# A change to a kernel

A Trainium2 kernel in raw Bass. Each change is traced through the code before it is run; then its result is given, and at the end why.

## The inputs

From the reference program:

~~~python
kernel_name = 'mk_seq_postln_d2_jaxref_r8_8f329f'
~~~

The reference program's inputs, by name, type and shape:

~~~text
L0_attn_x: float32 [2, 1024, 256]
L0_attn_w_qkv: float32 [256, 768]
L0_attn_w_out: float32 [256, 256]
L0_attn_ln_scale: float32 [16]
L0_attn_ln_bias: float32 [16]
L0_ffn_gate_w: float32 [2, 256]
L0_ffn_w_gate: float32 [2, 1024, 256]
L0_ffn_w_up: float32 [2, 1024, 256]
L0_ffn_w_down: float32 [2, 256, 1024]
L1_attn_Wq: float32 [256, 256]
L1_attn_bq: float32 [256]
L1_attn_Wk: float32 [256, 256]
L1_attn_bk: float32 [256]
L1_attn_Wv: float32 [256, 256]
L1_attn_bv: float32 [256]
L1_attn_Wo: float32 [256, 256]
L1_attn_bo: float32 [256]
L1_ffn_gate_w: float32 [256, 32]
L1_ffn_wg: float32 [32, 256, 96]
L1_ffn_wu: float32 [32, 256, 96]
L1_ffn_wd: float32 [32, 96, 256]
L1_ffn_sg: float32 [256, 192]
L1_ffn_su: float32 [256, 192]
L1_ffn_sd: float32 [192, 256]
~~~

## The kernel

This version passes the check below. Parts that the changes do not touch are left out, as marked.

~~~python
from contextlib import ExitStack
from itertools import count, zip_longest
import numpy as np
import concourse.bass as bass
from concourse import mybir
F32 = mybir.dt.float32
F32R = mybir.dt.float32r
BF16 = mybir.dt.bfloat16
ALU = mybir.AluOpType
ACT = mybir.ActivationFunctionType
X_AXIS = mybir.AxisListType.X
XY_AXES = mybir.AxisListType.XY
P = 128
BATCH, SEQ, CH = 2, 1024, 256
TILES = SEQ // P
HALF = TILES // 2
ALL_TILES = BATCH * TILES
KB = CH // P
BANK = 512
QCH = 512
EPS = 1e-5
WEIGHTS_AHEAD = 2
# ... lines 23 to 26 left out
class Signal:
    def __init__(self, sem, engine, step=1):
        self.sem, self.engine, self.step, self.at, self.sent = sem, engine, step, {}, 0
# ... lines 30 to 33 left out
    def by(self, *name):
        self.sent += self.step
        assert self.at[name] == self.sent, name
        return self.sem
class Queue:
    def __init__(self, eng):
        self.eng, self.reached = eng, {}
    def wait_ge(self, signal, *name):
        value = signal.at[name]
        if self.reached.get(signal.sem, 0) < value:
            self.eng.wait_ge(signal.sem, value)
# ... lines 45 to 54 stand in the diff
class Attention:
    def __init__(self, layer, heads, softmax, buf):
        self.layer, self.heads, self.softmax = layer, heads, softmax
        self.d = d = CH // heads
        self.rows = 32 if softmax else 64
        self.group = P // self.rows
        self.groups = heads // self.group
        self.quads = heads // 4
# ... lines 63 to 73 left out
        self.xt_hi = self.xt[:, 0:KB * SEQ].rearrange("p (k n) -> p k n", k=KB)
        self.xt_lo = self.xt[:, KB * SEQ:].rearrange("p (k n) -> p k n", k=KB)
        self.q_rows = buf("q_rows", [P, 2, TILES * P], F32R)
# ... lines 77 to 92 stand in the diff
        return slice(h % self.group * self.rows, (h % self.group + 1) * self.rows)
    def pieces(self, rows, slot):
        return rows[:, slot, :].rearrange("p (t h f) -> p t h f", t=TILES, h=self.group)
class Experts:
    def __init__(self, layer, groups, n_experts, buf):
        self.layer, self.groups, self.n = layer, groups, n_experts
        T = BATCH * SEQ
        E = n_experts
        self.xt_hi = buf("fxt_hi", [P, KB, T], F32R)
        self.xt_lo = buf("fxt_lo", [P, KB, T], F32R)
        self.parts = {n: (buf(f"{n}_hi", [P, 2, 1024], F32R), buf(f"{n}_lo", [P, 2, 1024], F32R))
                      for n in ("gate", "up", "down")}
# ... lines 105 to 129 left out
    def weights(self, name, n, j, k, slot):
        f0, width, tiles, kind = self.groups[n]
        at = k * width * tiles + j * width
        return tuple(p[:, slot, at:at + width] for p in self.parts[name])
OUT = 6 * BANK
ROUTER_BANKS = (2 * BANK, 5 * BANK)
MAX_PLANS = {
# ... lines 137 to 140 left out
    5: (((5, 2, 6, 0),), 8),
    6: (((6, 3, 7, 0),), 8),
    7: (((7, 4, 8, 0),), 8),
# ... lines 144 to 150 stand in the diff
def first_query(c, key):
    return max(key - 4 * c, 0) * P
def cut_places(A, g, t0, t1, which, half, slot):
    rows, slot = (A.q_rows, slot) if which == 0 else (A.k_rows, 0)
# ... lines 155 to 159 left out
def products(pe, dst, lhs, rhs, last=True):
# ... lines 161 to 163 left out
    for i, (a, c) in enumerate(terms):
        inst = pe.matmul(dst, a, c, start=i == 0, stop=last and i == len(terms) - 1)
# ... lines 166 to 168 left out
def build_program(nc, ins, out):
    ctx = ExitStack()
    with ctx:
        def sb(name, shape, dt=F32, stack=ctx):
            return stack.enter_context(nc.sbuf_tensor(name, shape, dt))
        def signal(name, engine, step=1):
            return Signal(ctx.enter_context(nc.semaphore(name)), engine, step)
        psum = ctx.enter_context(nc.psum_tensor("psum", [P, 8 * BANK], F32))
        def pair_of_banks(slot, n=1024):
            return psum[:, slot * 1024:slot * 1024 + n]
# ... lines 179 to 215 left out
        scored = signal("scored", "PE")
# ... lines 217 to 226 left out
        dve_set = signal("dve_set", "DVE")
        dve_cut = signal("dve_cut", "DVE")
        rotating = signal("rotating", "DVE")
        max_known = signal("max_known", "DVE")
# ... lines 231 to 241 left out
        def walk(work_of):
            latest = {}
            def do(unit, **what):
                if unit in work_of:
                    work_of[unit](**what)
            def mark(sig, *name):
                latest[sig.engine] = sig.event(*name)
                return latest[sig.engine]
            def fence():
# ... lines 251 to 256 stand in the diff
            def plan_to_channels(name, tiles, hi, lo, ready, free):
                slot, slot_free = pairs.take()
                mark(turned, *name)
# ... lines 260 to 262 left out
                do("to_channels", name=name, tiles=tiles, hi=hi, lo=lo, ready=ready, free=free, slot=slot,
                   slot_free=slot_free)
# ... lines 265 to 281 left out
            def plan_attention(A, start):
                L, poly = A.layer, not A.softmax
# ... lines 284 to 299 left out
                if L == 0:
                    for name in ("bias0", "bias1", "pick"):
                        loading(name)
                    for i in range(7):
# ... lines 304 to 313 stand in the diff
                        part()
                def x_to_channels(b, c, free):
                    cols = slice(c * 512, (c + 1) * 512)
                    return plan_to_channels(("x", L, b, c), [x[:, b * TILES + 4 * c + i, :] for i in range(4)],
                                            A.xt_hi[:, :, cols], A.xt_lo[:, :, cols], x_ready[2 * b + c], free)
                for b in range(BATCH):
                    before = before_next if b else start
                    xt_done = [first_chunk if b else x_to_channels(b, 0, before), x_to_channels(b, 1, before)]
                    qk_done, u_free = [()] * TILES, {}
                    def project(t):
                        slot, slot_free = pairs.take()
# ... lines 325 to 363 left out
                    def cut_parts(g, t0=0, t1=TILES, hurry=False):
# ... lines 365 to 369 left out
                        def step(which, half):
                            waits = (*qk_done[t0:t1], *rows_clear, *free,
# ... lines 372 to 384 left out
                            do("cut", A=A, g=g, t0=t0, t1=t1, hurry=hurry, which=which, half=half, slot=slot, name=name,
                               waits=waits)
# ... lines 387 to 390 left out
                    def turn(g, t0=0, t1=TILES):
                        slot, _, done = group[g]
                        if t0 == 0:
                            q_slot, q_free = qt_ring[0].take()
                            qt_at[g] = (q_slot, q_free, [])
                        q_slot, q_free, q_ready = qt_at[g]
                        if t0 == 0:
                            kt_at[g] = (*kt_ring.take(), [])
                        k_slot, k_free, k_ready = kt_at[g]
                        halves = range(t0 // 4, t1 // 4)
                        q_pair, q_pair_free = pairs.take()
                        mark(turned, "q", L, b, g, t0)
                        q_out = mark(act_copied, "qt", L, b, g, t0)
                        pairs.give(q_pair, q_out)
                        q_ready.append(q_out)
                        k_pair, k_pair_free = pairs.take()
                        k_gone = mark(turned, "k", L, b, g, t0)
                        if poly and t1 == TILES:
                            q_ring.give(slot, k_gone)
                        k_out = mark(act_copied, "kt", L, b, g, t0)
                        pairs.give(k_pair, k_out)
                        k_ready.append(k_out)
                        do("turn", A=A, b=b, g=g, t0=t0, t1=t1, slot=slot, done=done, q_slot=q_slot, q_free=q_free,
                           q_pair=q_pair, q_pair_free=q_pair_free, k_pair=k_pair, k_pair_free=k_pair_free,
                           k_slot=k_slot, k_free=k_free, before=before)
                        for half in halves:
# ... lines 417 to 437 stand in the diff
                        mark(pool_cut, "max", b, g, half, 0)
                        max_done["cut", g] = mark(pool_cut, "max", b, g, half)
                        do("cut_max", A=A, b=b, g=g, half=half, slot=group[g][0], known=max_done[g])
                    def turn_max(g, half):
                        slot = group[g][0]
                        pair, pair_free = pairs.take()
                        gone = mark(turned, "max", b, g, half)
                        if half:
                            q_ring.give(slot, gone)
                        else:
                            qt_at["max", g] = (*qt_ring[1].take(), [])
                        q_slot, q_free, q_ready = qt_at["max", g]
                        q_out = mark(act_copied, "max", b, g, half)
                        pairs.give(pair, q_out)
                        q_ready.append(q_out)
                        do("turn_max", A=A, b=b, g=g, half=half, slot=slot, pair=pair, pair_free=pair_free, q_slot=q_slot,
                           q_free=q_free, before=before)
# ... lines 455 to 461 stand in the diff
                        if closes:
                            if c == 0:
                                o_turn[quad] = (*oc_ring.take(), [])
# ... lines 465 to 474 stand in the diff
                        for h0 in (0, 2):
                            slot, slot_free = pairs.take()
                            if A.softmax:
                                q_slot, _, q_ready = qt_at["max", quad]
                                q_slot, q_ready, g = 2 + q_slot, (q_ready[c],), quad
                            else:
                                g = 2 * quad + h0 // 2
                                q_slot, _, q_ready = qt_at[g]
                            k_slot, _, k_ready = kt_at[g]
# ... lines 484 to 486 left out
                            on_pool = c == 1 and step == 3 and h0 == 0
                            if poly:
                                done = mark(pool_raised if on_pool else raised, L, b, quad, c, step, h0)
                            ready.append(done)
# ... lines 491 to 500 stand in the diff
                                masked = mark(pool_raised, L, b, quad, c, step, "masked", key)
# ... lines 502 to 508 stand in the diff
                            weigh()
                        oc, _, o_ready = o_turn[quad]
                        pair, pair_free = pairs.take()
# ... lines 512 to 521 left out
                    def turn_out(c, ready):
                        cols = slice(c * 512, (c + 1) * 512)
# ... lines 524 to 526 left out
                    def project_out(c):
                        slot, slot_free = pairs.take()
# ... lines 529 to 562 left out
                    else:
                        for g in (0, 1):
                            cut(g, HALF, TILES, hurry=True)
                            turn(g, HALF, TILES)
                    for quad in range(A.quads):
# ... lines 568 to 594 stand in the diff
                                for n in range(4):
                                    between.append((at + 0.8 * n, lambda g=g, n=n, parts=parts: (
                                        parts.extend(cut_parts(g) if n == 0 else []), parts[n]())))
                                between.append((at + 3.75, lambda g=g: turn(g)))
                        if quad == A.quads - 1:
                            half_done = []
                            between.append((5.5, lambda q=quad: half_done.append(normalize(q, 0, HALF))))
                            between.append((7, lambda: turn_out(0, half_done[0])))
# ... lines 603 to 609 stand in the diff
                                next(half_steps, None)
                        for _, what in between:
                            what()
                    while due:
# ... lines 614 to 624 left out
            def plan_experts(F, start):
# ... lines 626 to 631 left out
                def weight_parts(n):
# ... lines 633 to 638 left out
                    def cut(i, name, low):
# ... lines 640 to 644 left out
                        do("cut_weights", F=F, n=n, i=i, name=name, low=low, slot=box["slot"],
                           waits=(box["in"], *box["free"], *start))
# ... lines 647 to 650 left out
                xt_done = []
                for c in range(4):
                    cols = slice(c * 512, (c + 1) * 512)
# ... lines 654 to 660 stand in the diff
                comb_done, coef_ready, picks_ready = [], [], []
                if E != 2:
                    mark(dve_set, "score", L)
                    mark(dve_set, "comb", L)
# ... lines 665 to 668 left out
                def logits_parts():
# ... lines 670 to 678 left out
                    do("turn_logits", F=F, waits=(*read[0], *read[1]), start=start)
# ... lines 680 to 689 left out
                def routing_many():
# ... lines 691 to 714 left out
                    for c in range(4):
                        mark(turned, "comb", L, c)
                        done = mark(act_copied, L, "comb", c)
                        do("turn_comb", F=F, c=c, waits=(comb_done[c - 2],) if c > 1 else free)
# ... lines 719 to 804 left out
        def _(sync):
# ... lines 806 to 845 left out
            def bring_weights(F, n, free):
                f0, width, tiles, _ = F.groups[n]
                cols = width * tiles
# ... lines 849 to 864 left out
            walk(dict(begin=begin, attention_setup=attention_setup, bias_setup=bias_setup, router_setup=router_setup,
                     picks_setup=picks_setup, bring_weights=bring_weights, store=store))
            q.wait_ge(stored, ALL_TILES // 4 - 1)
# ... lines 868 to 873 stand in the diff
                return inst
            def to_channels(name, tiles, ready, slot, slot_free, **_):
                q.wait_ge(*ident_in)
                for e in (*ready, *slot_free):
# ... lines 878 to 880 left out
            def project(A, b, t, slot, slot_free, xt_done, w_ready, **_):
                cols = slice(t * P, (t + 1) * P)
                base = slot * 1024
# ... lines 884 to 887 left out
                for k in range(KB):
                    for a, w in ((A.xt_hi, A.w_hi), (A.xt_hi, A.w_lo), (A.xt_lo, A.w_hi)):
# ... lines 890 to 892 left out
                        inst = pe.matmul(psum[:, base + 512:base + 768], a[:, k, cols], w[:, k, 512:768],
                                         start=opens, stop=closes)
                if A.softmax:
                    q.wait_ge(pool_set, "bias", 6)
                    pe.matmul(psum[:, base:base + 512], ones[:], bias_rows[:, 0:512], start=False, stop=True)
                    inst = pe.matmul(psum[:, base + 512:base + 768], ones[:], bias_rows[:, 512:768],
                                     start=False, stop=True)
                inst.then_inc(projected.by(A.layer, b, t), 1)
            def turn(A, b, g, t0, t1, slot, done, q_pair, q_pair_free, k_pair, k_pair_free, **_):
                tiles = range(t0, t1)
                for e in (*done[0], *q_pair_free):
                    q.wait_ge(*e)
                transposes(pair_of_banks(q_pair), [A.q_rows[:, slot, t * P:(t + 1) * P].bitcast(F32) for t in tiles]
                           ).then_inc(turned.by("q", A.layer, b, g, t0), 1)
                for e in (*done[1], *k_pair_free):
# ... lines 908 to 929 stand in the diff
                inst.then_inc(max_scored.by(b, g, plan, h0), 1)
            def turn_max(A, b, g, half, slot, pair, pair_free, **_):
                q.wait_ge(pool_cut, "max", b, g, half)
                for e in pair_free:
                    q.wait_ge(*e)
# ... lines 935 to 941 stand in the diff
                masked = A.softmax and keys[0][0] >= 4 * c
                for n, (key, at) in enumerate(keys):
                    q0 = first_query(c, key)
                    early = max(0, q0 + 2 * P - QCH) if not masked else 0
                    for h in (h0, h0 + 1):
                        base = slot * 1024 + (h - h0) * 512 + at
                        rows = A.head_rows(h)
# ... lines 949 to 954 stand in the diff
                        bank = psum[:, slot * 1024 + (h - h0) * 512:slot * 1024 + (h - h0 + 1) * 512]
# ... lines 956 to 964 stand in the diff
                for n, (key, at) in enumerate(steps[step][0]):
                    q0 = first_query(c, key)
                    for h in range(4):
                        col = (4 * quad + h) * (A.d + 1)
                        inst = pe.matmul(psum[32 * h:32 * h + 32, bank + q0:bank + QCH], A.v[:, key, col:col + 32],
                                         A.probs[:, slot, h, at:at + QCH - q0], start=step == 0,
                                         stop=step == len(steps) - 1)
                inst.then_inc(weighed.by(A.layer, b, quad, c, step), 1)
# ... lines 973 to 977 left out
            def project_out(A, b, c, slot, slot_free, turned_out, wo_ready, **_):
                base = slot * 1024
# ... lines 980 to 990 left out
                inst.then_inc(projected.by(A.layer, b, "out", c), 1)
# ... lines 992 to 1001 left out
            def turn_logits(F, waits, **_):
                E = F.n
                for e in waits:
# ... lines 1005 to 1008 left out
                inst.then_inc(turned.by(F.layer, "logits"), 1)
            def turn_comb(F, c, waits):
                bank = (2 + 3 * (c % 2)) * BANK
                q.wait_ge(routed, F.layer, "share", 4)
                for e in waits:
# ... lines 1014 to 1035 left out
            def down(F, n, c, j, slot, w_slot, w_ready, first, last, out_free, **_):
# ... lines 1037 to 1041 left out
                for a, w in ((F.hid_hi, w_hi), (F.hid_hi, w_lo), (F.hid_lo, w_hi)):
                    q.wait_ge(*((act_cut if a is F.hid_hi else pool_cut), F.layer, n, c, j))
# ... lines 1044 to 1047 left out
                inst.then_inc(downed.by(F.layer, n, c, j), 1)
# ... lines 1049 to 1052 left out
        def _(act):
# ... lines 1054 to 1063 left out
            def to_channels(name, hi, free, slot, **_):
# ... lines 1065 to 1067 left out
                copy(hi, pair_of_banks(slot).rearrange("p (k n) -> p k n", k=KB)).then_inc(act_cut.by(*name), 1)
# ... lines 1069 to 1086 left out
            def cut(A, g, t0, t1, hurry, which, half, slot, name, waits):
# ... lines 1088 to 1090 left out
                for e in waits:
# ... lines 1092 to 1096 left out
            def turn(A, b, g, t0, t1, q_slot, q_free, q_pair, k_pair, k_slot, k_free, before, **_):
                cols, n = slice(t0 * P, t1 * P), (t1 - t0) * P
                q.wait_ge(turned, "q", A.layer, b, g, t0)
                for e in (*q_free, *before):
                    q.wait_ge(*e)
                copy(A.qt[:, q_slot, cols], pair_of_banks(q_pair, n)).then_inc(act_copied.by("qt", A.layer, b, g, t0), 1)
                q.wait_ge(turned, "k", A.layer, b, g, t0)
                for e in k_free:
                    q.wait_ge(*e)
                copy(A.kt[:, k_slot, cols], pair_of_banks(k_pair, n)).then_inc(act_copied.by("kt", A.layer, b, g, t0), 1)
            def turn_max(A, b, g, half, pair, q_slot, q_free, before, **_):
                q.wait_ge(turned, "max", b, g, half)
                for e in (*q_free, *before):
                    q.wait_ge(*e)
                copy(A.qt[:, 2 + q_slot, half * 512:(half + 1) * 512], pair_of_banks(pair, 512)
                     ).then_inc(act_copied.by("max", b, g, half), 1)
            def scores(A, b, quad, c, step, h0, p_slot, p_free, slot, qk_done, **_):
                view, dst = scored_view(A, c, step, h0, p_slot, slot)
                q.wait_ge(scored, A.layer, b, quad, c, step, h0)
                for e in (*p_free, *qk_done):
                    q.wait_ge(*e)
                act.activation(dst, view, ACT.Exp if A.softmax else ACT.Square
                               ).then_inc(exped.by(A.layer, b, quad, c, step, h0), 1)
            def weigh(A, b, quad, c, step, closes, oc, oc_free, **_):
                if not closes:
                    return
# ... lines 1123 to 1129 stand in the diff
                t0, t1 = 4 * g, 4 * g + 4
                q.wait_ge(normed, *names[2])
                act.activation(ln_sd[:, t0:t1], ln_sd[:, t0:t1], ACT.Sqrt).then_inc(rooted.by(*names[2]), 1)
# ... lines 1133 to 1140 left out
            def logits(F, c, start, **_):
                base = ROUTER_BANKS[c % 2]
# ... lines 1143 to 1147 left out
            def route_two(F):
                q.wait_ge(routed, F.layer, "before exp", 1)
# ... lines 1150 to 1173 left out
        def _(dve):
            q = Queue(dve)
            def begin():
# ... lines 1177 to 1179 left out
                dve.tensor_copy(later_bf[:], later[:]).then_inc(dve_set.by("masks"), 1)
            def attention_setup(A, start, **_):
# ... lines 1182 to 1186 left out
                if A.softmax:
                    q.wait_ge(pool_set, "k", L)
                    dve.memset(A.pieces(A.k_rows, 0)[:, :, :, 3 * A.d:3 * A.d + 2].bitcast(F32), 1.0
                               ).then_inc(dve_set.by("k", L), 1)
# ... lines 1191 to 1261 left out
            def cut(A, g, t0, t1, hurry, which, half, slot, name, waits):
# ... lines 1263 to 1268 left out
                                      ).then_inc(dve_cut.by(*name, 1), 1)
                elif A.softmax and which == 0:
                    for e in waits:
# ... lines 1272 to 1306 stand in the diff
                q.wait_ge(exped, A.layer, b, quad, c, step, h0)
                dve.tensor_tensor(dst, dst, dst, ALU.mult).then_inc(raised.by(A.layer, b, quad, c, step, h0), 1)
            def normalize(A, b, quad, t0, t1, pair, before, **_):
# ... lines 1310 to 1320 left out
            def project_out(A, b, c, slot, x_before, **_):
# ... lines 1322 to 1326 left out
                dve.tensor_tensor(xs, pair_of_banks(slot), xs, ALU.add).then_inc(added.by(A.layer, g), 1)
            def norm_moments(g, names, ready):
# ... lines 1329 to 1333 left out
                inst.then_inc(normed.by(*names[0]), 1)
# ... lines 1335 to 1337 left out
                inst.then_inc(normed.by(*names[1]), 1)
# ... lines 1339 to 1341 left out
            def norm_scale(g, names):
# ... lines 1343 to 1349 left out
                inst.then_inc(normed.by(*names[4]), 1)
            def picks_setup(F, start):
                for e in start:
                    q.wait_ge(*e)
                dve.memset(F.score[:], -1.0).then_inc(dve_set.by("score", F.layer), 1)
                dve.memset(F.comb_rows[:].bitcast(F32), 0.0).then_inc(dve_set.by("comb", F.layer), 1)
            def turn_logits(F, start, **_):
                E = F.n
# ... lines 1358 to 1362 left out
            def route_two(F):
                L, E = F.layer, F.n
                wide = [P, ALL_TILES, E]
                q.wait_ge(routed, L, "logits")
                dve.tensor_tensor(F.top[:], F.logits[:, :, 0], F.logits[:, :, 1], ALU.max
                                  ).then_inc(routed.by(L, "before exp", 0), 1)
                q.wait_ge(routed, L, "before exp", 0)
                dve.tensor_tensor(F.prob[:], F.logits[:], F.top[:].unsqueeze(2).to_broadcast(wide), ALU.subtract
                                  ).then_inc(routed.by(L, "before exp", 1), 1)
# ... lines 1372 to 1387 left out
            def route_score(F):
# ... lines 1389 to 1392 left out
                q.wait_ge(dve_set, "score", L)
                dve.reciprocal(F.score[:, :, 0:F.n], F.logits[:]).then_inc(routed.by(L, "score"), 1)
            def route_best(F, half):
# ... lines 1396 to 1398 left out
                inst.then_inc(routed.by(F.layer, "best", half), 1)
            def route_rest(F, half):
# ... lines 1401 to 1407 left out
                inst.then_inc(routed.by(L, "rest", half), 1)
            def route_pick(F):
                L, E = F.layer, F.n
# ... lines 1411 to 1416 left out
                dve.tensor_reduce(F.tot[:], F.comb[:], X_AXIS, ALU.add).then_inc(routed.by(L, "pick", 2), 1)
            def route_share(F):
                L, E = F.layer, F.n
# ... lines 1420 to 1428 left out
                q.wait_ge(dve_set, "comb", L)
# ... lines 1430 to 1473 left out
        def _(pool):
# ... lines 1475 to 1491 left out
            def bias_setup():
                def step(i, inst):
                    inst.then_inc(pool_set.by("bias", i), 1)
# ... lines 1495 to 1524 left out
            def cut(A, g, t0, t1, hurry, which, half, slot, name, waits):
# ... lines 1526 to 1528 left out
                for e in waits:
# ... lines 1530 to 1543 left out
            def cut_max(A, b, g, half, slot, known):
                t0, t1 = half * 4, half * 4 + 4
                nm = A.neg_max[:, g % 2, 0, t0:t1, :].unsqueeze(3)
                at = A.pieces(A.q_rows, slot)[:, t0:t1, :, 3 * A.d:3 * A.d + 1]
                at_lo = A.pieces(A.q_rows, slot)[:, t0:t1, :, 3 * A.d + 1:3 * A.d + 2]
                q.wait_ge(*known)
                copy(at, nm).then_inc(pool_cut.by("max", b, g, half, 0), 1)
                q.wait_ge(pool_cut, "max", b, g, half, 0)
                pool.tensor_tensor(at_lo, nm, at.bitcast(F32), ALU.subtract).then_inc(pool_cut.by("max", b, g, half), 1)
                q.wait_ge(pool_cut, "max", b, g, half)
            def scores(A, b, quad, c, step, h0, p_slot, slot, on_pool, **_):
                if A.softmax or not on_pool:
                    return
                view, dst = scored_view(A, c, step, h0, p_slot, slot)
                q.wait_ge(exped, A.layer, b, quad, c, step, h0)
                pool.tensor_tensor(dst, dst, dst, ALU.mult).then_inc(pool_raised.by(A.layer, b, quad, c, step, h0), 1)
                q.wait_ge(pool_raised, A.layer, b, quad, c, step, h0)
# ... lines 1561 to 1606 left out
    both = [np.stack([t * scale, t], 1).astype(np.float32) for t in (cos, sin)]
# ... lines 1608 to 1662 left out
~~~

## The check

Each version is built for the chip and then run in the instruction-level simulator with its race detector on. The run must end, and the outputs must be finite and agree with the reference within bounds. A version can fail by a data race, a semaphore race, a deadlock, NaN or inf, wrong values, a read of memory that it has not written, or a refusal by the build. The simulator fills memory that was never written with NaN and refuses most reads of bytes that still belong to an earlier tile.

## Change 1, to the kernel above

~~~diff
--- before.py
+++ after.py
@@ -45,10 +45,10 @@
             self.reached[signal.sem] = value
 class Ring:
     def __init__(self, n):
-        self.free, self.at = [()] * n, 0
+        self.free, self.at, self.n = [()] * n, 0, n
     def take(self):
         slot = self.at
-        self.at = (self.at + 1) % len(self.free)
+        self.at = (self.at + 1) % self.n
         return slot, self.free[slot]
     def give(self, slot, *events):
         self.free[slot] = events
@@ -77,16 +77,18 @@
         self.k_rows = buf("k_rows", [P, 1, TILES * P], F32R)
         self.qt = buf("qt", [P, 4, SEQ], F32R)
         self.kt = buf("kt", [P, 4, SEQ], F32R)
-        self.probs = buf("probs", [P, WEIGHTS_AHEAD + 2, 4, QCH])
+        self.probs = buf("probs", [P, WEIGHTS_AHEAD + 3, 4, QCH])
         self.o_cols = buf("o_cols", [P, 2, SEQ])
         self.ao = buf("ao", [P, TILES, CH])
         self.o_rcp = buf("o_rcp", [P, 2, TILES, 4])
         if softmax:
-            self.neg_max = buf("neg_max", [P, 3, 2, TILES, 4])
+            self.neg_max = buf("neg_max", [P, 2, 2, TILES, 4])
         else:
             self.qk_scale = buf("qk_scale", [P, d])
             self.qk_bias = buf("qk_bias", [P, d])
             self.mom = self.o_cols[:, 1, 0:ROTATING * 8 * heads].rearrange("p (u m g) -> p u m g", u=ROTATING, m=4)
+    def out_bank(self, c):
+        return (7 if self.softmax else 6 + c) * BANK
     def rotated(self, u, which):
         return self.probs[:, u // 2, 2 * (u % 2) + which, :]
     def head_rows(self, h):
@@ -144,7 +146,9 @@
     8: (((7, 0, 4, 0),), 0),
     9: (((4, 0, 2, 0), (6, 0, 3, 1)), 0),
 }
-FIRST_PLANS, LATER_PLANS = (3, 0, 1), (4, 5, 6, 7, 8, 9)
+FIRST_PLANS, LATER_PLANS = (3, 0, 1), (8, 9, 4, 5, 6, 7)
+PLAN_OF_STEP = (3, 0, 1, 8, 9, None, 4, 5, 6, 7)
+MAX_BANK = 4
 def key_steps(c):
     d = 4 * c
     return [([(key, 0)], QCH) for key in range(d + 1)] + [([(d + 3, 3 * P), (d + 1, 0)], QCH), ([(d + 2, 0)], 2 * P)]
@@ -251,6 +255,7 @@
                 return tuple(latest.values())
             norm_count = count()
             pairs = Ring(3)
+            singles = Ring(3)
             o_free = [(), ()]
             x_ready = [()] * (ALL_TILES // 4)
             stage_free = [()]
@@ -304,10 +309,15 @@
                         done = mark(pool_set, "bias", i)
                     do("bias_setup")
                     stage_free[0] = (wo_ready, done)
-                q_ring, probs_ring, oc_ring = Ring(2), Ring(WEIGHTS_AHEAD + 2), Ring(2)
+                q_ring, probs_ring, oc_ring = Ring(2), Ring(WEIGHTS_AHEAD + 3), Ring(2)
                 kt_ring = Ring(4)
                 qt_ring = (Ring(2), Ring(2)) if A.softmax else (Ring(4),)
                 k_turned = [(), ()]
+                if A.softmax:
+                    pairs.n, pairs.at = 2, 0
+                    for slot, free in enumerate((pairs.free[2], pairs.free[2], (*o_free[0], *o_free[1]))):
+                        singles.give(slot, *free)
+                    o_free[1] = o_free[0] = (*o_free[0], *o_free[1])
                 norms_due = []
                 def norm():
                     for part in plan_norm(norms_due.pop(0)):
@@ -417,21 +427,23 @@
                             k_turned[half] = (k_gone,)
                     max_done = {}
                     def max_units(plans=FIRST_PLANS + LATER_PLANS):
-                        return [(plan, h0) for plan in plans for h0 in (0, 2)]
-                    def max_unit(g, unit):
-                        plan, h0 = unit
-                        slot, slot_free = pairs.take()
+                        return [(plan, h0) for plan in plans for h0 in (2, 0)]
+                    def max_places(g, plan, h0):
                         q_slot, _, q_ready = qt_at[g]
                         k_slot, _, k_ready = kt_at[g]
+                        cut_before = (max_done["cut", g - 2],) if ("cut", g - 2) in max_done else ()
+                        taken = [singles.take() for _ in range(2)]
                         gone = mark(max_scored, b, g, plan, h0)
-                        known = mark(max_known, b, g, plan, h0)
-                        pairs.give(slot, known)
-                        cut_before = (max_done["cut", g - 2],) if ("cut", g - 2) in max_done else ()
-                        do("max_unit", A=A, b=b, g=g, plan=plan, h0=h0, slot=slot, q_slot=q_slot, k_slot=k_slot,
-                           waits=(*slot_free, *q_ready, *k_ready, *cut_before), before=before)
-                        if unit == (LATER_PLANS[-1], 2):
+                        for i, (slot, _) in enumerate(taken):
+                            max_done[g] = mark(max_known, b, g, plan, h0 + i)
+                            singles.give(slot, max_done[g])
+                        if (plan, h0) == (LATER_PLANS[-1], 0):
                             qt_ring[0].give(q_slot, gone)
-                        max_done[g] = known
+                        return dict(g=g, plan=plan, h0=h0, banks=tuple(MAX_BANK + slot for slot, _ in taken),
+                                    free=tuple(free for _, free in taken), q_slot=q_slot, k_slot=k_slot,
+                                    rows_ready=(*q_ready, *k_ready, *cut_before))
+                    def max_unit(g, unit):
+                        do("max_unit", A=A, b=b, before=before, maxima=max_places(g, *unit))
                     def cut_max(g, half):
                         if half:
                             max_done[g] = mark(max_known, b, g, "both")
@@ -455,7 +467,8 @@
                     due, o_turn = [], {}
                     def weigh():
                         quad, c, step, slot, ready = due.pop(0)
-                        bank_free = o_free[c] if step == 0 else ()
+                        bank = 0 if A.softmax else c
+                        bank_free = o_free[bank] if step == 0 else ()
                         done = mark(weighed, L, b, quad, c, step)
                         probs_ring.give(slot, done)
                         closes, oc, oc_free = step == len(key_steps(c)) - 1, None, ()
@@ -465,10 +478,13 @@
                             oc, oc_free = o_turn[quad][0:2]
                             o_out = mark(act_copied, "o", L, b, quad, c)
                             o_turn[quad][2].append(o_out)
-                            o_free[c] = (o_out,)
+                            o_free[bank] = (o_out,)
                         do("weigh", A=A, b=b, quad=quad, c=c, step=step, slot=slot,
                            waits=(*ready, *bank_free), closes=closes, oc=oc, oc_free=oc_free)
-                    def weights(quad, c, step):
+                    def weigh_due():
+                        while due and len(due) >= WEIGHTS_AHEAD + (A.softmax and due[0][2] == 0):
+                            weigh()
+                    def weights(quad, c, step, maxima=((), ())):
                         keys, w = key_steps(c)[step]
                         p_slot, p_free = probs_ring.take()
                         ready = []
@@ -491,10 +507,16 @@
                             if c == 1 and step == len(key_steps(c)) - 1 and (poly or h0):
                                 kt_ring.give(k_slot, gone)
                                 qt_ring[-1].give(q_slot % 2 if A.softmax else q_slot, gone)
+                            units = maxima[h0 // 2]
                             do("scores", A=A, b=b, quad=quad, c=c, step=step, h0=h0, p_slot=p_slot, p_free=p_free,
                                slot=slot, slot_free=slot_free, q_slot=q_slot, k_slot=k_slot,
-                               rows_ready=(*q_ready, *k_ready), qk_done=tuple(qk_done), on_pool=on_pool)
+                               rows_ready=(*q_ready, *k_ready), qk_done=tuple(qk_done), on_pool=on_pool,
+                               before=before, maxima=max_places(*units[0]) if units else None)
+                            for unit in units[1:]:
+                                max_unit(unit[0], unit[1:])
                             if h0 == 0:
+                                if A.softmax:
+                                    weigh_due()
                                 yield
                         if keys[0][0] >= 4 * c and poly:
                             for key, _ in keys:
@@ -502,7 +524,7 @@
                             do("mask_weights", A=A, b=b, quad=quad, c=c, step=step, p_slot=p_slot, ready=tuple(ready))
                             ready = [masked]
                         due.append((quad, c, step, p_slot, tuple(ready)))
-                        if len(due) > WEIGHTS_AHEAD:
+                        if poly and len(due) > WEIGHTS_AHEAD:
                             weigh()
                     def normalize(quad, t0=0, t1=TILES):
                         while due and due[0][0] == quad and due[0][1] * 4 < t1:
@@ -568,27 +590,27 @@
                         between = [(4, norm)] if norms_due and quad < 2 else []
                         if quad:
                             between.append((2.5, lambda q=quad - 1: normalize(q)))
+                        beside = [[] for _ in range(2 * len(PLAN_OF_STEP))]
                         if A.softmax:
-                            begin = 0 if quad else 2.5
-                            if not quad:
-                                units = max_units(LATER_PLANS)
-                                for n, unit in enumerate(units):
-                                    between.append((n * begin / len(units), lambda unit=unit: max_unit(0, unit)))
+                            if quad:
+                                for n, plan in enumerate(PLAN_OF_STEP):
+                                    if plan is not None and quad + 1 < A.quads:
+                                        for half in range(2):
+                                            beside[2 * n + half].append((quad + 1, plan, 2 - 2 * half))
+                            else:
+                                for n, unit in enumerate(max_units(LATER_PLANS)):
+                                    beside[n // 2].append((0, *unit))
+                                for n, unit in enumerate(max_units()):
+                                    beside[6 + (n // 2 if n < 8 else n - 4)].append((1, *unit))
                                 between.append((1.5, lambda: turn(1)))
-                            between.append((begin, lambda q=quad: cut_max(q, 1)))
-                            between.append((2.5 if quad else 3, lambda q=quad: turn_max(q, 1)))
+                            between.append((0 if quad else 2.8, lambda q=quad: cut_max(q, 1)))
+                            between.append((2 if quad else 2.9, lambda q=quad: turn_max(q, 1)))
                             if quad + 2 < A.quads:
                                 between.append((3.5, lambda q=quad + 2: cut(q)))
-                                between.append((7.5, lambda q=quad + 2: turn(q)))
+                                between.append((7, lambda q=quad + 2: turn(q)))
                             if quad + 1 < A.quads:
-                                units = max_units()
-                                for n, unit in enumerate(units):
-                                    between.append((0.25 + begin + n * (9.5 - begin) / len(units),
-                                                    lambda q=quad + 1, unit=unit: max_unit(q, unit)))
-                                    if unit == (FIRST_PLANS[-1], 2):
-                                        between.append((0.25 + begin + (n + 0.5) * (9.5 - begin) / len(units),
-                                                        lambda q=quad + 1: cut_max(q, 0)))
-                                between.append((8.5, lambda q=quad + 1: turn_max(q, 0)))
+                                between.append((2.8 if quad else 5, lambda q=quad + 1: cut_max(q, 0)))
+                                between.append((5 if quad else 8, lambda q=quad + 1: turn_max(q, 0)))
                         elif quad + 1 < A.quads:
                             for g, at in ((2 * quad + 2, 0), (2 * quad + 3, 3.5)):
                                 parts = []
@@ -603,7 +625,7 @@
                             between.append((8.5, lambda: project_out(0)))
                         between.sort(key=lambda p: p[0])
                         for n, (c, step) in enumerate((c, step) for c in range(SEQ // QCH) for step in range(len(key_steps(c)))):
-                            half_steps = weights(quad, c, step)
+                            half_steps = weights(quad, c, step, beside[2 * n:2 * n + 2])
                             for at in (n, n + 0.5) if A.softmax else (n, n):
                                 while between and between[0][0] <= at:
                                     between.pop(0)[1]()
@@ -654,7 +676,8 @@
                     xt_done.append(plan_to_channels(("fx", L, c), [x[:, 4 * c + i, :] for i in range(4)],
                                                     F.xt_hi[:, :, cols], F.xt_lo[:, :, cols], x_ready[c], start))
                 banks = Ring(2)
-                all_pairs = tuple(e for free in pairs.free for e in free)
+                pairs.n, pairs.at = 3, 0
+                all_pairs = tuple(e for free in (*pairs.free, *singles.free) for e in free)
                 for slot in range(2):
                     banks.give(slot, *all_pairs)
                 out_free = [tuple(e for free in o_free for e in free) + all_pairs]
@@ -868,6 +891,7 @@
         @block.tensor
         def _(pe):
             q = Queue(pe)
+            scored_max = [None]
             def transposes(dst, tiles):
                 for i, tile in enumerate(tiles):
                     inst = pe.transpose(dst[:, i * P:(i + 1) * P], tile, ident[:])
@@ -908,22 +932,35 @@
                     q.wait_ge(*e)
                 transposes(pair_of_banks(k_pair), [A.k_rows[:, 0, t * P:(t + 1) * P].bitcast(F32) for t in tiles]
                            ).then_inc(turned.by("k", A.layer, b, g, t0), 1)
-            def max_unit(A, b, g, plan, h0, slot, q_slot, k_slot, waits, **_):
+            def max_unit(A, b, maxima, **_):
+                score_maxima(A, maxima, range(2))
+                mask_maxima(A, b, maxima)
+            def score_maxima(A, maxima, which):
+                g, plan, h0, banks, free, q_slot, k_slot, rows_ready = maxima.values()
                 parts, masked = MAX_PLANS[plan]
-                for e in waits:
-                    q.wait_ge(*e)
-                q.wait_ge(dve_set, "masks")
-                for n, (tile, k0, k1, at) in enumerate(parts):
-                    for h in (h0, h0 + 1):
-                        base = slot * 1024 + (h - h0) * 512 + at * P
-                        rows = A.head_rows(h)
-                        inst = pe.matmul(psum[:, base:base + (k1 - k0) * P],
-                                         A.qt[rows, q_slot, tile * P:(tile + 1) * P], A.kt[rows, k_slot, k0 * P:k1 * P],
-                                         start=n == 0 or not masked, stop=not masked, skip_group_check=True)
+                for e in rows_ready:
+                    q.wait_ge(*e)
+                for n in which:
+                    if n < len(parts):
+                        tile, k0, k1, at = parts[n]
+                        for i in range(2):
+                            for e in free[i]:
+                                q.wait_ge(*e)
+                            rows = A.head_rows(h0 + i)
+                            base = banks[i] * BANK + at * P
+                            scored_max[0] = pe.matmul(
+                                psum[:, base:base + (k1 - k0) * P], A.qt[rows, q_slot, tile * P:(tile + 1) * P],
+                                A.kt[rows, k_slot, k0 * P:k1 * P], start=n == 0 or not masked, stop=not masked,
+                                skip_group_check=True)
+            def mask_maxima(A, b, maxima):
+                g, plan, h0, banks = [maxima[name] for name in ("g", "plan", "h0", "banks")]
+                masked = MAX_PLANS[plan][1]
                 blocks = [n for n in range(4) if masked >> n & 1]
+                inst = scored_max[0]
                 if blocks:
-                    for h in (h0, h0 + 1):
-                        bank = psum[:, slot * 1024 + (h - h0) * 512:slot * 1024 + (h - h0 + 1) * 512]
+                    q.wait_ge(dve_set, "masks")
+                    for i in range(2):
+                        bank = psum[:, banks[i] * BANK:(banks[i] + 1) * BANK]
                         dst = bank.rearrange("p (s n) -> p s n", s=4)[:, blocks[0]:blocks[-1] + 1:3, :]
                         inst = pe.matmul(dst, ident_bf[:], later_bf[:, 0, :].unsqueeze(1).to_broadcast([P, len(blocks), P]),
                                          start=False, stop=True, skip_group_check=True)
@@ -935,7 +972,7 @@
                 transposes(pair_of_banks(pair), [A.q_rows[:, slot, t * P:(t + 1) * P].bitcast(F32)
                                                  for t in range(half * 4, half * 4 + 4)]
                            ).then_inc(turned.by("max", b, g, half), 1)
-            def scores(A, b, quad, c, step, h0, slot, slot_free, q_slot, k_slot, rows_ready, **_):
+            def scores(A, b, quad, c, step, h0, slot, slot_free, q_slot, k_slot, rows_ready, maxima, **_):
                 keys, w = key_steps(c)[step]
                 for e in (*slot_free, *rows_ready):
                     q.wait_ge(*e)
@@ -949,6 +986,10 @@
                         inst = pe.matmul(psum[:, base - early:base + QCH - q0], A.kt[rows, k_slot, key * P:(key + 1) * P],
                                          A.qt[rows, q_slot, c * QCH + q0 - early:(c + 1) * QCH],
                                          start=n == 0 or not masked, stop=not masked, skip_group_check=True)
+                    if n == len(keys) - 1 and not masked:
+                        inst.then_inc(scored.by(A.layer, b, quad, c, step, h0), 1)
+                    if maxima:
+                        score_maxima(A, maxima, range(n, n + 1 if n < len(keys) - 1 else 2))
                 if masked:
                     q.wait_ge(dve_set, "masks")
                     for h in (h0, h0 + 1):
@@ -956,9 +997,11 @@
                         dst = bank.rearrange("p (s n) -> p s n", s=4)[:, 0:3 * len(keys) - 2:3, :]
                         inst = pe.matmul(dst, ident_bf[:], later_bf[:, 1, :].unsqueeze(1).to_broadcast([P, len(keys), P]),
                                          start=False, stop=True, skip_group_check=True)
-                inst.then_inc(scored.by(A.layer, b, quad, c, step, h0), 1)
+                    inst.then_inc(scored.by(A.layer, b, quad, c, step, h0), 1)
+                if maxima:
+                    mask_maxima(A, b, maxima)
             def weigh(A, b, quad, c, step, slot, waits, **_):
-                bank = (6 + c) * BANK
+                bank = A.out_bank(c)
                 steps = key_steps(c)
                 for e in waits:
                     q.wait_ge(*e)
@@ -1123,7 +1166,7 @@
                 q.wait_ge(weighed, A.layer, b, quad, c, step)
                 for e in oc_free:
                     q.wait_ge(*e)
-                bank = (6 + c) * BANK
+                bank = A.out_bank(c)
                 copy(A.o_cols[:, oc, c * QCH:(c + 1) * QCH], psum[:, bank:bank + QCH]
                      ).then_inc(act_copied.by("o", A.layer, b, quad, c), 1)
             def norm_root(g, names):
@@ -1272,35 +1315,29 @@
                         q.wait_ge(*e)
                     dve.memset(A.pieces(A.q_rows, slot)[:, t0:t1, :, 3 * A.d:3 * A.d + 2].bitcast(F32), 0.0
                                ).then_inc(dve_cut.by(*name, 2), 1)
-            def max_unit(A, b, g, plan, h0, slot, before, **_):
+            def max_unit(A, b, before, maxima):
+                g, plan, h0, banks = [maxima[name] for name in ("g", "plan", "h0", "banks")]
+                parts = MAX_PLANS[plan][0]
                 q.wait_ge(max_scored, b, g, plan, h0)
                 for e in before:
                     q.wait_ge(*e)
-                both = pair_of_banks(slot).rearrange("p (h n) -> p h n", h=2)
-                flat = A.neg_max[:, :, :, :, :].rearrange("p s u t h -> p (s u t h)")
-                def place(tile, k1):
-                    return (g % 2 * 2 + (0 if k1 == tile + 1 else 1)) * 4 * TILES + tile * 4 + h0
-                parts = MAX_PLANS[plan][0]
-                if plan == 1:
-                    to = [place(tile, k1) for tile, k0, k1, at in reversed(parts)]
-                    n = to[1] - to[0]
-                    inst = dve.tensor_reduce(
-                        flat[:, to[0]:to[0] + 2 * n].rearrange("p (s n) -> p s n", s=2)[:, :, 0:2],
-                        both.rearrange("p h (s n) -> p s h n", s=2), X_AXIS, ALU.max, negate=True)
-                else:
+                for i in range(2):
+                    bank = psum[:, banks[i] * BANK:(banks[i] + 1) * BANK]
                     for tile, k0, k1, at in parts:
                         cols = 1 if (tile, at) in ((0, 0), (4, 0)) and len(parts) == 2 else k1 - k0
-                        to = place(tile, k1)
-                        inst = dve.tensor_reduce(flat[:, to:to + 2], both[:, :, at * P:(at + cols) * P], X_AXIS, ALU.max,
-                                                 negate=True)
-                inst.then_inc(max_known.by(b, g, plan, h0), 1)
+                        last = k1 == tile + 1
+                        inst = dve.tensor_reduce(A.neg_max[:, g % 2, 0 if last else 1, tile, h0 + i:h0 + i + 1],
+                                                 bank[:, at * P:(at + cols) * P], X_AXIS, ALU.max, negate=True)
+                    inst.then_inc(max_known.by(b, g, plan, h0 + i), 1)
             def cut_max(A, b, g, half, **_):
                 if half:
                     nm = A.neg_max[:, g % 2, 0, HALF:TILES, :]
-                    q.wait_ge(max_known, b, g, LATER_PLANS[-1], 2)
+                    q.wait_ge(max_known, b, g, LATER_PLANS[-1], 1)
                     dve.tensor_tensor(nm, nm, A.neg_max[:, g % 2, 1, HALF:TILES, :], ALU.min
                                       ).then_inc(max_known.by(b, g, "both"), 1)
-            def scores(A, b, quad, c, step, h0, p_slot, slot, on_pool, **_):
+            def scores(A, b, quad, c, step, h0, p_slot, slot, on_pool, before, maxima, **_):
+                if maxima:
+                    max_unit(A, b, before, maxima)
                 if A.softmax or on_pool:
                     return
                 view, dst = scored_view(A, c, step, h0, p_slot, slot)
~~~

### Trace

1. The diff, hunk by hunk.
- `Ring` gains `n`; `take` wraps at `self.n`.
- `probs` goes from 4 to 5 slots, `neg_max` from 3 to 2; `out_bank` gives bank 7 for softmax, 6+c for poly.
- Plan order becomes 3,0,1,8,9,4,5,6,7; adds `PLAN_OF_STEP` and `MAX_BANK = 4`.
- `singles = Ring(3)` (banks 4, 5, 6); softmax sets `pairs.n = 2` (banks 0-3); `probs_ring` has 5.
- `max_unit` splits into `max_places` plus `do`; `max_known` is marked per head.
- `weigh` uses `o_free[0]` for softmax; `weigh_due` is new; `weights` carries `maxima`.
- The schedule moves to `beside`; `plan_experts` resets `pairs.n` and adds `singles.free`.
- PE: `score_maxima` and `mask_maxima`, interleaved in `scores`. ACT: `out_bank`. DVE: per-bank reduces, run at the head of `scores`.

2. Bank ownership. Softmax: pairs 0-3, singles 4-6, output 7, disjoint. The singles start with `pairs.free[2]` twice and `(*o_free[0], *o_free[1])`, so banks 4, 5 and 6 inherit their last users. The right side of `o_free[1] = o_free[0] = (...)` is evaluated first, so bank 7 inherits both.

3. Ring of singles. Unit 0 takes 0,1; unit 1 takes 2,0; unit 2 takes 1,2. Could a unit wait on itself? Both takes precede both gives, so unit 1's slot 0 carries unit 0's `max_known` for its first head. PE waits `free[i]` before each bank's matmul, and DVE increments after the last reduce of that bank. Heads in different row tiles write different banks inside a unit, and reuse of a bank passes through a DVE read. The PSUM page's row-tile collision is not met.

4. Does the 2-slot pair ring hand out a slot that was never given back? In the printed `turn`, q_pair is given before k_pair is taken, and `turn_max` takes and gives at once. The give for `project` and `weights` is left out. Nothing printed holds three pairs.

5. Signal order. `max_scored` is marked once per unit and incremented once in `mask_maxima`, in plan order. `max_known` is marked `h0 + i` for i=0,1, and DVE calls `max_known.by(b, g, plan, h0 + i)` in the same order. Units run h0=2 then 0 and end at plan 7, so the last name is (7, 1), which `cut_max` waits for. `qt_ring[0].give` tests `(LATER_PLANS[-1], 0)`, also the last. The unpacking of `maxima.values()` matches the dict's eight keys in order.

6. Schedule, quad 0. Key steps are 3 for c=0 and 7 for c=1, so `beside` has 20 entries. Twelve LATER units for g=0 go to `beside[0..5]`, finished at step 2.5. `cut_max(0,1)` at 2.8 and `turn_max(0,1)` at 2.9 are popped at 3, before the generator reads `q_ready[1]`. For g=1, n=0..7 go to entries 6..9 and n=8..17 to 10..19; `turn(1)` at 1.5 precedes them. FIRST units n=0..5 are in 6..8, before `cut_max(1,0)` at 5.

7. Middle and last quads. Steps 0, 1, 2 carry plans 3, 0, 1; `cut_max(q+1,0)` at 2.8 is popped at 3. Step 9 second half carries (7,0), and the next quad opens with `cut_max(q,1)` at 0. `turn_max(q,1)` at 2 precedes step 3. `turn(q+2)` at 7 takes the slot of g=q, given before that quad's step 3. `cut(q+2)` at 3.5 follows the `q_ring.give`. The last quad adds no units.

8. `neg_max` with two slots. Was the third needed? The old plan 1 used a strided view of length 2n that could run past two slots; the direct index `g % 2` needs two. Reuse by g waits for `max_done["cut", g - 2]` on PE, then `max_scored` on DVE. `cut_max(quad-1, 1)` was planned in the previous quad, so the key exists.

9. Plan contents. Plan 9 has tile 4 writing blocks 0-1 and tile 6 writing 1-3. Part 0 still precedes part 1 in each bank with `start` true, and tile 4 reduces one block. Plan 1's parts are left out; its former special branch reduced 256 columns per part, and the generic path uses `k1 - k0`, the same unless a part is (0,0) or (4,0). The destination formula is unchanged.

10. Interleave in `scores`. With one key the range is `range(0, 2)`; with two keys, `range(0,1)` then `range(1,2)`. No part is lost. Unmasked scores increment `scored` before maxima; masked scores increment it after their mask matmul. Could `max_scored` sit on a stale instruction? In quad 0 step 0, plan 8 is unmasked, so `inst = scored_max[0]` is the last maxima matmul, with the score mask matmul issued after it. The increment still marks completion of both banks, because matmuls complete in program order as the Trainium skill's TensorE page says. Attaching it late changes only the object. The PE event of a fence taken right there would miss `scored`, but its ACT event, `exped`, waits for it, and later units follow.

11. Deadlock. PE may hold a masked `scored` behind `free[i]`. Those are `max_known` events of earlier units, whose `max_scored` PE already issued. DVE waits only for this unit's `max_scored`. Every printed wait names an event planned earlier or produced by an earlier stage of the same unit, so no cycle forms.

12. Weighing. Threshold is 2, or 3 when the head is step 0. A step starts with at most 3 due, plus its own slot: 4 of 5 in `probs`. With due = steps 0,1,2, `weigh_due` pops 0, then 1, leaving 2. For bank 7, c=1 step 0 waits `o_free[0]`, the ACT copy of c=0, and the next quad's step 0 waits the c=1 copy. `start=step == 0` then covers the full 512 columns. Accumulation groups never overlap. Poly keeps `len(due) > WEIGHTS_AHEAD` and banks 6+c.

13. Handover to experts. `all_pairs` includes `singles.free`, so banks 4-6 are guarded by the last `max_known`; `out_free` adds both `o_free` entries, covering bank 7. After the softmax layer the four x chunks still use two pairs, then `pairs.n = 3`. Poly passes empty lists, so `maxima` is None and DVE skips it.

14. Operands and space. The reduces read one PSUM bank, `[P, cols*128]`, and write `[P, 1]` fp32 in SBUF: legal on VectorE. The softmax layer's SBUF growth is 8192 - 256 = 7936 bytes per partition; the total cannot be formed, since allocations are left out.

15. Forecast. No printed line leaves an access unordered. The riskiest new access is PE writing a single bank after a per-head release, closed by `singles.give(slot, max_done[g])` with the `free[i]` wait. Residual risk is the SBUF total and unseen users of the pairs. The version is expected to pass.

Verdict before the run: it passes the check (chance of passing: 77 in 100).

### Result

The version passed the check. It also gave the right result on a Trainium2 chip.

## Why change 1 passed

A near version deadlocked:

~~~text
DeadlockException: Deadlock detected!
simulate(): machine quiescent with 35 timeline(s) still parked — deadlock:
  core 0 I-100: parked on SemWait { wait: SyncWait { sync_type: semaphore, id: 122, ant_name: Some("added"), wait_mode: sem_ge_imm, wait_value: Some(72), wait_reg: None }, receive_overhead_ns: 0 }
  core 0 I-13261: parked on SemWait { wait: SyncWait { sync_type: semaphore, id: 102, ant_name: Some("turned"), wait_mode: sem_ge_imm, wait_value: Some(73), wait_reg: None }, receive_overhead_ns: 8 }
[cut]
~~~

From that version to this one:

~~~diff
--- before.py
+++ after.py
@@ -604,5 +604,5 @@
                                     beside[6 + (n // 2 if n < 8 else n - 4)].append((1, *unit))
                                 between.append((1.5, lambda: turn(1)))
-                            between.append((0 if quad else 2.5, lambda q=quad: cut_max(q, 1)))
+                            between.append((0 if quad else 2.8, lambda q=quad: cut_max(q, 1)))
                             between.append((2 if quad else 2.9, lambda q=quad: turn_max(q, 1)))
                             if quad + 2 < A.quads:
@@ -610,5 +610,5 @@
                                 between.append((7, lambda q=quad + 2: turn(q)))
                             if quad + 1 < A.quads:
-                                between.append((2.5 if quad else 5, lambda q=quad + 1: cut_max(q, 0)))
+                                between.append((2.8 if quad else 5, lambda q=quad + 1: cut_max(q, 0)))
                                 between.append((5 if quad else 8, lambda q=quad + 1: turn_max(q, 0)))
                         elif quad + 1 < A.quads:
~~~

The easiest place to break is the order in which `cut_max(0, 1)` meets the last maxima of g=0. In quad 0, `beside[n // 2].append((0, *unit))` puts (7, 2) and (7, 0) in `beside[5]`, which `weights` hands out in the second half of step 2: (7, 2) through `scores`, (7, 0) through `max_unit`. The loop pops `between` entries up to `at` before `next(half_steps, None)`, so an entry at 2.5 runs ahead of `beside[5]`. An entry at 2.8 waits for `at` = 3.

The line that keeps it right is `between.append((0 if quad else 2.8, lambda q=quad: cut_max(q, 1)))`. With 2.5, VectorE reaches `q.wait_ge(max_known, b, g, LATER_PLANS[-1], 1)` before its own `max_unit` for (7, 0), whose reduces raise that semaphore. VectorE issues in order, so it waits for itself.

The message prints only waits on `added` and `turned`, and its list is cut. They are likely downstream: `added` is raised by VectorE, and `turned` by PE, which stalls once VectorE frees no banks. The rule comes from the code.

The other moved line, `cut_max(q + 1, 0)` for later quads, had stood ahead of `beside[5]` with (plan 1, h0=0). Its `known` would then cover only heads 2 and 3 of plan 1; that effect was not run.

The trace in hindsight. Step 6 decided it: it places the twelve g=0 units in `beside[0..5]`, "finished at step 2.5", and has `cut_max(0,1)` popped at 3. Recounted, six plans by two halves give 12, and n=10 and 11 fall in entry 5. Step 7 does the same for `cut_max(q+1,0)`. Neither says that 2.5 would have hung VectorE, and step 11 closes deadlock in general terms.

Step 11 is false in two details. VectorE's `max_unit` waits for the `before` events as well as for `max_scored`, and the first users of the singles wait for the events that the ring inherits, not for `max_known`. Both kinds of event come from earlier work, so the conclusion stands. Step 12's due count and, for the softmax layer, step 14's 7936 bytes hold on recount.

Steps 4 and 9 rested partly on left-out lines (`project`, plan 1's parts), and step 14 left the SBUF total open. The pass settles these for this build, and the chip run gave the right result.

To carry over. When work is moved between a timed list and a half-step generator, list for each half which is issued first. Check that an in-order engine never waits for a semaphore value that only its own later instruction can reach.
